# A change to a kernel

A Trainium2 kernel in raw Bass. Each change is traced through the code before it is run; then its result is given, and at the end why.

## The inputs

From the reference program:

~~~python
kernel_name = 'mk_hybrid_d1_jaxref_r8_39ab5f'
~~~

The reference program's inputs, by name, type and shape:

~~~text
L0_attn_a_content: float32 [4, 1024, 128]
L0_attn_a_Wq: float32 [128, 128]
L0_attn_a_Wk: float32 [128, 128]
L0_attn_a_Wv: float32 [128, 128]
L0_attn_b_w_qkv: float32 [384, 128]
L0_attn_b_w_out: float32 [128, 128]
L0_attn_b_b_out: float32 [128]
L0_ffn_router_w: float32 [128, 8]
L0_ffn_expert_bias: float32 [8]
L0_ffn_w1: float32 [8, 128, 128]
L0_ffn_w2: float32 [8, 128, 128]
L0_ffn_w3: float32 [8, 128, 128]
L0_ffn_sw1: float32 [128, 128]
L0_ffn_sw2: float32 [128, 128]
L0_ffn_sw3: float32 [128, 128]
~~~

## The kernel

This version passes the check below. Parts that the changes do not touch are left out, as marked.

~~~python
from contextlib import ExitStack
import numpy as np
import concourse.bass as bass
from concourse import mybir
F32 = mybir.dt.float32
BF16 = mybir.dt.bfloat16
F32R = mybir.dt.float32r
ALU = mybir.AluOpType
ACT = mybir.ActivationFunctionType
AX = mybir.AxisListType
P = 128
B = 4
S = 1024
D = 128
HD = 8
NG = 4
GH = 4
GR = GH * HD
NT = S // P
TILES = B * NT
CHUNK = 512
CT = CHUNK // P
CHUNKS = B * S // CHUNK
HALVES = S // CHUNK
E = 8
NE = E + 1
PRODUCTS = 3
ROWS = PRODUCTS * HD
MAXROW = ROWS
TILE_ROWS = 32
LIMBS = 2
SLOTS = 4
HEADS = NG * GH
EPS = 1e-5
SCALE = float(HD) ** -0.5
DMA = 16
GROUPS = B * NG
UNITS = NT * HALVES * 2
BLOCKS = HALVES * NT
EXPS = BLOCKS * GH
STEPS = GROUPS * UNITS
EXP_HEADS = (2, 3, 0, 1)
FFN_UNITS = HALVES * NE
LAYER_UNITS = B * FFN_UNITS
PROB_SLOTS = 4
E_BANKS = 3
WEIGH_LAG = 2
SUMS_AT = 6
A_LEAD = 44
B_LEAD = 96
B_RATE = 0.9
RELOAD = 10
LOADS = 2 * GH
ONE, TWO = "one bank", "two banks"
RING = {"turn": ONE, "v": ONE, "logits": ONE, "h1": ONE, "y": ONE, "exp": ONE, "oturn": ONE, "omix": ONE,
        "qk": TWO, "scores": TWO, "maxima": TWO, "sums": TWO, "h3": TWO}
class Buffers:
    pass
def heads_of(unit):
    pair = unit % 2
    return 2 * pair, 2 * pair + 1
def tile_half_of(unit):
    return divmod(unit % UNITS // 2, HALVES)
def group_of(n):
    return n // GROUPS, n % GROUPS // NG, n % NG
def masked_after(n):
    return n < GROUPS
# ... lines 68 to 78 left out
def diagonal(blk):
    return masked_after(blk // BLOCKS) and blk % BLOCKS % NT // CT == blk % BLOCKS // NT
def spread(work, first, last):
    out = {}
    for i, item in enumerate(work):
        out.setdefault(first + i * (last - first) // max(len(work), 1), []).append(item)
    return out
def normed(layer, c):
    return [("stats", layer, c), ("apply", layer, c)]
def projected(layer, c):
    uses = 2 if layer == 2 else 1
    return ([("turn", layer, c)] + [("qk", layer, c, use) for use in range(uses)]
            + [("v", layer, c), ("store", layer, c)])
def prepared(layer, c):
    return normed(layer, c) + [("turn", layer, c), ("logits", layer, c)]
def scores_of(unit):
    items = [("scores", unit)]
    if unit % UNITS == 1 and unit % STEPS > 1:
        items.append(("maxima", unit // UNITS - 1))
    if unit % STEPS == STEPS - 1:
        items.append(("maxima", unit // UNITS))
    return items
def attention(layer, lead, rate, side):
    base = layer * GROUPS
    at = {}
    for unit in range(lead, STEPS):
        n = unit // UNITS
        step = int((unit - lead) / rate)
        if n >= SLOTS and rate < 1:
            step = max(step, UNITS * (n - SLOTS + 1) + RELOAD)
        at.setdefault(step, []).append(unit)
    items = []
    for step in range(STEPS):
        blk, part = divmod(step + layer * STEPS, 2)
        n = blk // BLOCKS
        if step % UNITS == 0:
            following = n + SLOTS - 1
            if n > base and following < base + GROUPS:
                items.append(("load", following))
        for unit in at.get(step, ()):
            items += scores_of(unit + layer * STEPS)
        if step % UNITS == SUMS_AT and n > base:
            items.append(("sums", n - 1))
        items += side.get(step, [])
        for k in range(2):
            items.append(("exp", blk, part * 2 + k))
            whole = blk + 1 - WEIGH_LAG - base * BLOCKS
            if part and not k and whole > 0 and whole % NT == 0:
                items.append(("copy", *divmod(whole // NT - 1 + base * HALVES, HALVES)))
        if part and diagonal(blk):
            items.append(("mask", blk))
        if blk >= WEIGH_LAG + base * BLOCKS:
            items.append(("weigh", blk - WEIGH_LAG, part))
    last = (base + GROUPS) * BLOCKS
    for blk in range(last - WEIGH_LAG, last):
        items += [("weigh", blk, 0), ("weigh", blk, 1)]
    items += [("copy", base + GROUPS - 1, HALVES - 1), ("sums", base + GROUPS - 1)]
    return items
def feed_forward(layer, side):
    first = layer // 2 * LAYER_UNITS
    items = [("h1", first), ("h3", first)]
    for k in range(LAYER_UNITS):
        items += side.get(k, [])
        if k + 1 < LAYER_UNITS:
            items += [("h1", first + k + 1), ("h3", first + k + 1)]
        items.append(("y", first + k))
        if layer == 3 and k % NE == NE - 1:
            items.append(("out", k // NE))
    return items
def add_side(side, more):
    for at, items in more.items():
        side.setdefault(at, []).extend(items)
def make_plan():
    plan = []
    for c in range(4):
        plan += normed(0, c) + projected(0, c)
        if c == 1:
            plan += [("load", n) for n in range(SLOTS)] + [("wsplit",)]
    rest = [item for c in range(4, CHUNKS) for item in normed(0, c) + projected(0, c)]
    side = spread(rest, 0, A_LEAD - 4)
    for unit in range(A_LEAD):
        plan += scores_of(unit) + side.get(unit, [])
    side = {}
    for b in range(2):
        for h in range(HALVES):
            add_side(side, spread(prepared(1, b * HALVES + h), (b + 1) * NG * UNITS + SUMS_AT + 4 + 8 * h,
                                  (b + 1) * NG * UNITS + SUMS_AT + 12 + 8 * h))
    add_side(side, {STEPS - 30: [("chain", 1, 0)], STEPS - 20: [("chain", 1, 1)], 60: [("bweights",)]})
    plan += attention(0, A_LEAD, 1.0, side)
    side = {}
    for b in range(2, B):
        at = (b - 1) * FFN_UNITS
        for h in range(HALVES):
            add_side(side, spread(prepared(1, b * HALVES + h), at + 1 + 4 * h, at + 5 + 4 * h))
        add_side(side, {at + 11: [("chain", 1, b)]})
    late = []
    for c in range(CHUNKS):
        work = normed(2, c) + projected(2, c)
        at = (c + 1) * NE + 1
        if at + 6 < LAYER_UNITS:
            add_side(side, spread(work, at, at + 6))
        else:
            late += work
        if c == 1:
            add_side(side, {at + 7: [("load", GROUPS + n) for n in range(SLOTS)]})
    begin = 2 * NE + 14
    for unit in range(B_LEAD):
        at = begin + unit * (LAYER_UNITS - begin) // B_LEAD
        add_side(side, {at: scores_of(unit + STEPS)})
    plan += feed_forward(1, side)
    side = spread(late, 2, 42)
    for b in range(B - 1):
        begin = (b + 1) * NG * UNITS + SUMS_AT + 2
        mixing = [item for h in range(HALVES) for item in (("oturn", b * HALVES + h), ("omix", b * HALVES + h))]
        add_side(side, spread(mixing, begin, begin + 16))
        if b < 2:
            for h in range(HALVES):
                add_side(side, spread(prepared(3, b * HALVES + h), begin + 20 + 8 * h, begin + 28 + 8 * h))
    add_side(side, {STEPS - 30: [("chain", 3, 0)], STEPS - 20: [("chain", 3, 1)]})
    plan += attention(1, B_LEAD, B_RATE, side)
    side = {}
    add_side(side, spread([item for h in range(HALVES) for item in (("oturn", 6 + h), ("omix", 6 + h))], 2, 8))
    for b in range(2, B):
        at = (b - 1) * FFN_UNITS
        for h in range(HALVES):
            add_side(side, spread(prepared(3, b * HALVES + h), at + 1 + 4 * h, at + 5 + 4 * h))
        add_side(side, {at + 11: [("chain", 3, b)]})
    plan += feed_forward(3, side)
    return plan
class Counts:
    def __init__(self, plan):
        self.uses = {ONE: {}, TWO: {}}
        self.kind = {}
        for item in plan:
# ... lines 213 to 217 left out
        self.turns, self.scaled = {}, {}
        for item in plan:
# ... lines 220 to 224 left out
        for item in plan:
# ... lines 226 to 228 left out
    def use(self, *item):
        return self.uses[RING[item[0]]][item]
    def nth(self, *item):
        return self.kind[item[0]][item]
    def readers_of_turn(self, t):
        item = next(item for item, k in self.turns.items() if k == t)
        if item[0] == "oturn":
            return [("omix", item[1])]
        _, layer, c = item
        if layer % 2:
            return [("logits", layer, c)]
        return [("qk", layer, c, 1 if layer == 2 else 0), ("v", layer, c)]
def allocate(nc, ctx):
    m = Buffers()
    def sb(name, shape, dt=F32):
        return ctx.enter_context(nc.sbuf_tensor(name, shape, dt))
# ... lines 245 to 257 left out
    m.stats = sb("stats", [P, 2, CT, 6])
    m.mv = sb("mv", [P, 2, CT, 2])
    m.shifted = sb("shifted", [P, 2, CT])
    m.mean = sb("mean", [P, TILES])
    m.rstd = sb("rstd", [P, TILES])
    m.expo = sb("expo", [P, CT])
    m.xn = sb("xn", [P, 2, CHUNK])
    m.xt = sb("xt", [P, 2, CHUNK])
    m.x_hi, m.x_lo = (sb(name, [P, 2, S], F32R) for name in ("x_hi", "x_lo"))
    m.limbs = sb("limbs", [P, LIMBS, 2 * CHUNK], F32R)
    m.prod_c = sb("prod_c", [P, 2 * CHUNK])
    m.prod_s = sb("prod_s", [P, 2 * CHUNK])
# ... lines 270 to 288 left out
    m.logits = sb("logits", [P, 2, NT, E])
# ... lines 290 to 292 left out
    ps_one = ctx.enter_context(nc.psum_tensor("ps_one", [P, 2, CHUNK], F32))
    ps_two = ctx.enter_context(nc.psum_tensor("ps_two", [P, 2, 2 * CHUNK], F32))
    ps_sum = ctx.enter_context(nc.psum_tensor("ps_sum", [P, 2, CHUNK], F32))
# ... lines 296 to 298 left out
    m.qk_rows = nc.dram_tensor("qk_rows", (B, 2, PRODUCTS, P, S), F32R, kind="Internal").ap()
    return m
def signals(nc, ctx):
    s = Buffers()
    def sem(name):
        return ctx.enter_context(nc.semaphore(name))
    s.x_loaded = [sem(f"x_loaded{b}") for b in range(B)]
    s.a_weights, s.raw_weights, s.b_weights, s.other_weights = (
        sem(f"{k}_weights") for k in ("a", "raw", "b", "other"))
    s.cleared, s.constants, s.w_high, s.w_split = (sem(k) for k in ("cleared", "constants", "w_high", "w_split"))
    s.moments, s.stats_done, s.stats_kept, s.shifted, s.rstd_done, s.xn_done = (
        sem(k) for k in ("moments", "stats_done", "stats_kept", "shifted", "rstd_done", "xn_done"))
    s.filled = {ONE: sem("filled_one"), TWO: sem("filled_two")}
    s.freed = {ONE: sem("freed_one"), TWO: sem("freed_two")}
    s.x_low, s.product, s.rotated, s.high, s.low = (sem(k) for k in ("x_low", "product", "rotated", "high", "low"))
    s.stored = sem("stored")
    s.group_loaded = [sem(f"group_loaded{slot}") for slot in range(SLOTS)]
    s.combined, s.split, s.max_loaded = (sem(k) for k in ("combined", "split", "max_loaded"))
    s.masked, s.weighed, s.acc_copied, s.acc_cleared = (
        sem(k) for k in ("masked", "weighed", "acc_copied", "acc_cleared"))
    s.inverted, s.headed = (sem(k) for k in ("inverted", "headed"))
    s.silu_done, s.added = sem("silu_done"), sem("added")
    s.biased = sem("biased")
    s.step, s.exped, s.gated = (sem(k) for k in ("step", "exped", "gated"))
    s.put = sem("put")
    return s
def tile_cols(tile):
    return slice(tile * D, (tile + 1) * D)
def chunk_cols(c):
    return slice(c * CHUNK, (c + 1) * CHUNK)
def half_slot(c):
    return c // HALVES % 2, slice(c % HALVES * CHUNK, (c % HALVES + 1) * CHUNK)
def ffn_unit(k):
    c, e = divmod(k % LAYER_UNITS, NE)
    return 1 + k // LAYER_UNITS * 2, c, e
def sync_program(sp, m, s, a, out, plan, counts):
    def first_loads():
        def x_load(b):
            sp.dma_start(m.x[:, b * NT * D:(b + 1) * NT * D].rearrange("p (t d) -> p t d", d=D),
                         a["x"][b, :, :].rearrange("(t p) d -> p t d", p=P)).then_inc(s.x_loaded[b], DMA)
        x_load(0)
        for dst, src in ((m.w_q[:, 0, 0, :], a["a_wq"]), (m.w_q[:, 1, 0, :], a["a_wk"]), (m.w_v[:, :], a["a_wv"])):
            sp.dma_start(dst, src).then_inc(s.a_weights, DMA)
        for b in range(1, B):
            x_load(b)
        for n, (routed, shared) in enumerate((("w1", "sw1"), ("w3", "sw3"))):
            sp.dma_start(m.raw_w13[:, n, 0:E, :], a[routed].rearrange("e i o -> i e o")).then_inc(s.raw_weights, DMA)
            sp.dma_start(m.raw_w13[:, n, E, :], a[shared]).then_inc(s.raw_weights, DMA)
        sp.dma_start(m.w2[:, 0:E, :], a["w2"].rearrange("e i o -> i e o")).then_inc(s.other_weights, DMA)
        sp.dma_start(m.w2[:, E, :], a["sw2"]).then_inc(s.other_weights, DMA)
        for dst, src in ((m.w_out[:, :], a["b_wout"]), (m.b_out[:, :], a["b_bias"].partition_broadcast(P)),
                         (m.w_router[:, :], a["router"]), (m.e_bias[:, :], a["e_bias"].partition_broadcast(P))):
            sp.dma_start(dst, src).then_inc(s.other_weights, DMA)
    def b_weights():
        last = ("qk", 0, CHUNKS - 1, 0), ("v", 0, CHUNKS - 1)
        for item in last:
            sp.wait_ge(s.filled[RING[item[0]]], counts.use(*item) + 1)
        for dst, src in ((m.w_q[:, 0, 0, :], a["b_wq"]), (m.w_q[:, 1, 0, :], a["b_wk"]),
                         (m.w_q[:, 0, 1, :], a["b_wq_swapped"]), (m.w_q[:, 1, 1, :], a["b_wk_swapped"]),
                         (m.w_v[:, :], a["b_wv"]), (m.rope[:, :, :], a["rope"])):
            sp.dma_start(dst, src).then_inc(s.b_weights, DMA)
    def store(layer, c):
        b, h = divmod(c, HALVES)
        n = counts.nth("store", layer, c)
        for limb, done in ((0, s.high), (1, s.low)):
            sp.wait_ge(done, n + 1)
            for i, order in enumerate(((0, 0, 1), (0, 1, 0))):
                for row in range(PRODUCTS):
                    if order[row] == limb:
                        sp.dma_start(m.qk_rows[b, i, row, :, h * CHUNK:(h + 1) * CHUNK].bitcast(F32),
                                     m.limbs[:, limb, i * CHUNK:(i + 1) * CHUNK].bitcast(F32)).then_inc(s.stored, DMA)
    def load(n):
        layer, b, g = group_of(n)
        sp.wait_ge(s.stored, DMA * 2 * PRODUCTS * (counts.nth("store", layer * 2, b * HALVES + 1) + 1))
        if n >= SLOTS:
            last = ("exp", (n - SLOTS + 1) * BLOCKS - 1, GH - 1)
            sp.wait_ge(s.filled[ONE], counts.use(*last) + 1)
        for i, dst in enumerate((m.qx, m.kx)):
            for h in range(GH):
                sp.dma_start(dst[TILE_ROWS * h:TILE_ROWS * h + ROWS, n % SLOTS, :].bitcast(F32),
                             m.qk_rows[b, i, :, g * GR + h:(g + 1) * GR:GH, :].bitcast(F32)
                             ).then_inc(s.group_loaded[n % SLOTS], DMA)
    def load_maxima(n):
        for limb in range(LIMBS):
            sp.wait_ge(s.split, LIMBS * n + limb + 1)
            for h in range(GH):
                row = TILE_ROWS * h + MAXROW + limb
                sp.dma_start(m.qx[row:row + 1, n % SLOTS, :].bitcast(F32).rearrange("p (t q) -> p t q", q=P),
                             m.mlimbs[h * NT:(h + 1) * NT, limb, :].bitcast(F32)).then_inc(s.max_loaded, DMA)
    def store_out(c):
        b, h = divmod(c, HALVES)
        sp.wait_ge(s.added, counts.scaled[("y", LAYER_UNITS + (c + 1) * NE - 1)] + 1)
        rows = out[b, h * CHUNK:(h + 1) * CHUNK, :].rearrange("(t p) d -> p t d", p=P)
        sp.dma_start(rows, m.x[:, chunk_cols(c)].rearrange("p (t d) -> p t d", d=D)).then_inc(s.put, DMA)
    first_loads()
    for kind, *of in plan:
# ... lines 395 to 402 left out
        elif kind == "out":
            store_out(*of)
    sp.wait_ge(s.put, DMA * CHUNKS)
    sp.wait_ge(s.a_weights, DMA * 3)
    sp.wait_ge(s.b_weights, DMA * 6)
    sp.wait_ge(s.raw_weights, DMA * 4)
    sp.wait_ge(s.other_weights, DMA * 6)
def pool_program(pool, m, s, plan, counts):
    def clear():
# ... lines 412 to 426 left out
    def split_weights():
        pool.wait_ge(s.raw_weights, DMA * 4)
        for n in range(2):
            pool.tensor_scalar(m.w_hi[:, n, :, :], m.raw_w13[:, n, :, :], 1.0, 0.0, ALU.mult, ALU.add
                               ).then_inc(s.w_high, 1)
            pool.wait_ge(s.w_high, n + 1)
            pool.tensor_tensor(m.w_lo[:, n, :, :], m.raw_w13[:, n, :, :], m.w_hi[:, n, :, :].bitcast(F32),
                               ALU.subtract).then_inc(s.w_split, 1)
    def deviations(layer, c):
        i = counts.nth("stats", layer, c)
        pool.wait_ge(s.stats_kept, i + 1)
        if i >= 2:
            pool.wait_ge(s.rstd_done, i - 1)
        pool.tensor_scalar(m.shifted[:, i % 2, :], m.mv[:, i % 2, :, 1], EPS, 0.0, ALU.add, ALU.add
                           ).then_inc(s.shifted, 1)
        pool.wait_ge(s.shifted, i + 1)
        pool.tensor_tensor(m.rstd[:, c * CT:(c + 1) * CT], m.shifted[:, i % 2, :], m.expo[:, :], ALU.pow
                           ).then_inc(s.rstd_done, 1)
    def apply(layer, c):
        i = counts.nth("apply", layer, c)
        pool.wait_ge(s.rstd_done, counts.nth("stats", layer, c) + 1)
        if i >= 2:
            turned = [item for item in counts.turns if item[0] == "turn"][i - 2]
            pool.wait_ge(s.filled[ONE], counts.use(*turned) + 1)
        for t in range(CT):
            tile = c * CT + t
            last = pool.tensor_scalar(m.xn[:, i % 2, t * P:(t + 1) * P], m.x[:, tile_cols(tile)],
                                      m.mean[:, tile:tile + 1], m.rstd[:, tile:tile + 1], ALU.subtract, ALU.mult)
        last.then_inc(s.xn_done, 1)
    def low_of_x(layer, c):
        slot, cols = half_slot(c)
        t = counts.turns[("turn", layer, c)]
        pool.wait_ge(s.freed[ONE], counts.use("turn", layer, c) + 1)
        pool.tensor_tensor(m.x_lo[:, slot, cols], m.xt[:, t % 2, :], m.x_hi[:, slot, cols].bitcast(F32),
                           ALU.subtract).then_inc(s.x_low, 1)
    def rotate(layer, c):
        pool.wait_ge(s.product, c + 1)
        pool.tensor_tensor(m.prod_c[:, :], m.prod_c[:, :], m.prod_s[:, :], ALU.add).then_inc(s.rotated, 1)
        n = counts.nth("store", layer, c)
        pool.wait_ge(s.high, n + 1)
        pool.tensor_tensor(m.limbs[:, 1, :], m.prod_c[:, :], m.limbs[:, 0, :].bitcast(F32), ALU.subtract
                           ).then_inc(s.low, 1)
    def split_max(n):
        pool.wait_ge(s.freed[TWO], counts.use("maxima", n) + 1)
        if n:
            pool.wait_ge(s.max_loaded, DMA * LIMBS * GH * n)
        pool.tensor_scalar(m.mlimbs[:, 0, :], m.turned_max[:, :], 1.0, 0.0, ALU.mult, ALU.add).then_inc(s.split, 1)
        pool.wait_ge(s.split, LIMBS * n + 1)
        pool.tensor_tensor(m.mlimbs[:, 1, :], m.turned_max[:, :], m.mlimbs[:, 0, :].bitcast(F32), ALU.subtract
                           ).then_inc(s.split, 1)
    def mask(blk):
        d = counts.nth("mask", blk)
        pool.wait_ge(s.freed[ONE], counts.use("exp", blk, GH - 1) + 1)
        if d >= 2:
            earlier = [item for item in counts.kind["mask"]][d - 2][1]
            pool.wait_ge(s.weighed, earlier + 1)
        at = blk % CT * P
        pool.tensor_tensor(m.pdiag[:, d % 2, :, :], m.probs[:, blk % PROB_SLOTS, :, at:at + P],
                           m.causal[:, :].unsqueeze(1).to_broadcast([P, GH, P]), ALU.mult).then_inc(s.masked, 1)
    def add_heads(n):
        _, b, g = group_of(n)
        cols = m.x[:, b * NT * D:(b + 1) * NT * D].rearrange("p (t d) -> p t d", t=NT)[:, :, g * GR:(g + 1) * GR]
        pool.wait_ge(s.freed[TWO], counts.use("sums", n) + 1)
        pool.tensor_tensor(cols, cols, m.heads[:, :, :, :].rearrange("p t h d -> p t (h d)"), ALU.add
                           ).then_inc(s.headed, 1)
    def add_scaled(item, c):
        i = counts.scaled[item]
        x = m.x[:, chunk_cols(c)]
        pool.wait_ge(s.freed[ONE], counts.use(*item) + 1)
        if i:
            pool.wait_ge(s.added, i)
        pool.tensor_tensor(x, x, m.scaled[:, i % 2, :], ALU.add).then_inc(s.added, 1)
    def add_bias(c):
        x = m.x[:, chunk_cols(c)].rearrange("p (t d) -> p t d", d=D)
        pool.wait_ge(s.added, counts.scaled[("y", (c + 1) * NE - 1)] + 1)
        pool.wait_ge(s.other_weights, DMA * 6)
        pool.wait_ge(s.xn_done, counts.nth("apply", 2, c) + 1)
        pool.wait_ge(s.stats_kept, counts.nth("stats", 2, c) + 1)
        pool.tensor_tensor(x, x, m.b_out[:, :].unsqueeze(1).to_broadcast([P, CT, D]), ALU.add).then_inc(s.biased, 1)
    clear()
    for item in plan:
        kind, *of = item
        if kind == "wsplit":
            split_weights()
        elif kind == "stats":
            deviations(*of)
        elif kind == "apply":
            apply(*of)
            if of[0] == 2:
                add_bias(of[1])
        elif kind == "turn" and of[0] % 2:
            low_of_x(*of)
        elif kind == "qk" and of[2] == 1:
            rotate(*of[:2])
        elif kind == "maxima":
            split_max(*of)
        elif kind == "mask":
            mask(*of)
        elif kind == "sums" and masked_after(of[0]):
            add_heads(*of)
# ... lines 527 to 531 left out
def scalar_program(act, m, s, plan, counts):
    def take(item):
        count = counts.use(*item)
        act.wait_ge(s.filled[ONE], count + 1)
        return m.one[count % E_BANKS]
    def turn(item):
        bank = take(item)
        t = counts.turns[item]
        if t >= 2:
            for reader in counts.readers_of_turn(t - 2):
                act.wait_ge(s.filled[RING[reader[0]]], counts.use(*reader) + 1)
            done = [k for k in counts.turns if k[0] == "turn" and k[1] % 2 and counts.turns[k] <= t - 2]
            if done:
                act.wait_ge(s.x_low, len(done))
        if item[0] == "oturn" or item[1] % 2 == 0:
            act.activation(m.xt[:, t % 2, :], bank, ACT.Copy).then_inc(s.freed[ONE], 1)
            return
        layer, c = item[1:]
        act.activation(m.xt[:, t % 2, :], bank, ACT.Copy)
        slot, cols = half_slot(c)
        before = layer // 2 * LAYER_UNITS + (c // HALVES - 1) * FFN_UNITS - 1
        if before >= 0:
            act.wait_ge(s.filled[TWO], counts.use("h3", before) + 1)
        act.activation(m.x_hi[:, slot, cols], bank, ACT.Copy).then_inc(s.freed[ONE], 1)
    def high_limb(layer, c, use):
        n = counts.nth("store", layer, c)
        if n:
            act.wait_ge(s.stored, DMA * 2 * PRODUCTS * n)
        if layer == 0:
            count = counts.use("qk", layer, c, use)
            act.wait_ge(s.filled[TWO], count + 1)
            source = m.two[count % 2]
        else:
            act.wait_ge(s.rotated, c + 1)
            source = m.prod_c[:, :]
        act.activation(m.limbs[:, 0, :], source, ACT.Copy).then_inc(s.high, 1)
    def values(layer, c):
        bank = take(("v", layer, c)).rearrange("p (t n d h) -> p t n h d", t=CT, n=NG, h=GH)
        act.wait_ge(s.constants, 1)
        if layer == 2:
            act.wait_ge(s.weighed, GROUPS * BLOCKS)
        for n in range(NG):
            last = act.activation(m.vg[:, c * CT:(c + 1) * CT, n * GH:(n + 1) * GH, 0:HD], bank[:, :, n, :, :], ACT.Copy)
        last.then_inc(s.freed[ONE], 1)
# ... lines 576 to 584 left out
    def copy_sums(n, half):
        act.wait_ge(s.weighed, BLOCKS * n + NT * (half + 1))
        if n:
            act.wait_ge(s.filled[TWO], counts.use("sums", n - 1) + 1)
        act.activation(m.sums[:, half * CHUNK:(half + 1) * CHUNK], m.acc, ACT.Copy).then_inc(s.acc_copied, 1)
    def keep_logits(layer, c):
        bank = take(("logits", layer, c))
# ... lines 592 to 594 left out
        if chains:
            act.wait_ge(s.gated, counts.nth(*chains[-1]) + 1)
        act.activation(m.logits[:, b % 2, h * CT:(h + 1) * CT, :].rearrange("p t e -> p (t e)"), bank[:, 0:CT * E],
                       ACT.Copy).then_inc(s.freed[ONE], 1)
    def chain_exp(layer, b):
        i = counts.nth("chain", layer, b)
        act.wait_ge(s.step, CHAIN * i + 2)
        act.activation(m.room[:, 0, :, :], m.room[:, 0, :, :], ACT.Exp).then_inc(s.exped, 1)
    def gate_silu(k):
        bank = take(("h1", k))
        if k >= 2:
            act.wait_ge(s.freed[TWO], counts.use("h3", k - 2) + 1)
        act.activation(m.silu[:, k % 2, :], bank, ACT.Silu).then_inc(s.silu_done, 1)
        act.wait_ge(s.silu_done, k + 1)
        act.sem_inc(s.freed[ONE], 1)
    def scale(item):
        bank = take(item)
        layer, c, e = ffn_unit(item[1])
        i = counts.scaled[item]
        act.wait_ge(s.gated, counts.nth("chain", layer, c // HALVES) + 1)
        act.wait_ge(s.constants, 1)
        if i >= 2:
# ... lines 617 to 621 left out
    def mixed(item):
        bank = take(item)
        i = counts.scaled[item]
        if i >= 2:
            act.wait_ge(s.added, i - 1)
        act.activation(m.scaled[:, i % 2, :], bank, ACT.Copy).then_inc(s.freed[ONE], 1)
    for item in plan:
        kind, *of = item
        if kind in ("turn", "oturn"):
            turn(item)
        elif kind == "qk" and of[2] == (1 if of[0] == 2 else 0):
            high_limb(*of)
        elif kind == "v":
            values(*of)
        elif kind == "exp":
            exponent(*of)
        elif kind == "copy":
            copy_sums(*of)
# ... lines 640 to 649 left out
CHAIN = 19
def vector_program(dve, m, s, plan, counts):
    def take(item):
        count = counts.use(*item)
        dve.wait_ge(s.filled[TWO], count + 1)
        return m.two[count % 2]
    def statistics(layer, c):
        i = counts.nth("stats", layer, c)
        b = c // HALVES
        if layer == 0:
            dve.wait_ge(s.x_loaded[b], DMA)
        elif layer == 1:
            dve.wait_ge(s.headed, (b + 1) * NG)
        elif layer == 2:
            dve.wait_ge(s.added, counts.scaled[("y", (c + 1) * NE - 1)] + 1)
        else:
            dve.wait_ge(s.added, counts.scaled[("omix", c)] + 1)
        if i >= 2:
            dve.wait_ge(s.rstd_done, i - 1)
        for t in range(CT):
            dve.bn_stats(m.stats[:, i % 2, t, :], m.x[:, tile_cols(c * CT + t)]).then_inc(s.moments, 1)
        dve.wait_ge(s.moments, (i + 1) * CT)
        for t in range(CT):
            dve.bn_aggr(m.mv[:, i % 2, t, :], m.stats[:, i % 2, t, :]).then_inc(s.stats_done, 1)
        dve.wait_ge(s.stats_done, (i + 1) * CT)
        applied = [item for item in counts.kind["apply"] if item[2] == c and item[1] < layer]
        if applied:
            dve.wait_ge(s.xn_done, counts.nth(*applied[-1]) + 1)
        dve.tensor_copy(m.mean[:, c * CT:(c + 1) * CT], m.mv[:, i % 2, :, 0]).then_inc(s.stats_kept, 1)
    def low_limb(layer, c):
        ps = take(("qk", layer, c, 0))
        dve.wait_ge(s.high, counts.nth("store", layer, c) + 1)
        dve.tensor_tensor(m.limbs[:, 1, :], ps, m.limbs[:, 0, :].bitcast(F32), ALU.subtract).then_inc(s.low, 1)
        dve.wait_ge(s.low, counts.nth("store", layer, c) + 1)
        dve.sem_inc(s.freed[TWO], 1)
    def rope_product(layer, c, use):
        ps = take(("qk", layer, c, use))
        dve.wait_ge(s.b_weights, DMA * 6)
        n = counts.nth("store", layer, c)
        if c and use == 0:
            dve.wait_ge(s.low, n)
        if c and use:
            dve.wait_ge(s.rotated, c)
        h = c % HALVES
        table = m.rope[:, use, h * CHUNK:(h + 1) * CHUNK].unsqueeze(1).to_broadcast([P, 2, CHUNK])
        dst = m.prod_s if use else m.prod_c
        dve.tensor_tensor(dst[:, :].rearrange("p (i n) -> p i n", i=2), ps.rearrange("p (i n) -> p i n", i=2), table,
                          ALU.mult).then_inc(s.freed[TWO], 1)
        if use:
            dve.wait_ge(s.freed[TWO], counts.use("qk", layer, c, use) + 1)
            dve.sem_inc(s.product, 1)
    def take_max(unit):
        ps = take(("scores", unit))
        i, half = tile_half_of(unit)
        first = heads_of(unit)[0] * NT + i
        dve.tensor_reduce(m.negmax[:, unit // UNITS % 2, half, first:first + NT + 1:NT],
                          ps.rearrange("p (h k) -> p h k", h=2), AX.X, ALU.max, negate=True
                          ).then_inc(s.freed[TWO], 1)
    def combine(n):
        last = counts.use("scores", (n + 1) * UNITS - 1)
        dve.wait_ge(s.freed[TWO], last + 1)
        if n:
            dve.wait_ge(s.split, LIMBS * n)
        dve.tensor_tensor(m.lowest[:, :], m.negmax[:, n % 2, 0, :], m.negmax[:, n % 2, 1, :], ALU.min
                          ).then_inc(s.combined, 1)
    def copy_max(n):
        ps = take(("maxima", n))
        dve.tensor_copy(m.turned_max[:, :], ps[0:GH * NT, 0:P]).then_inc(s.freed[TWO], 1)
    def finish(n):
        ps = take(("sums", n))
        _, b, g = group_of(n)
        src = ps.rearrange("p (t h r) -> p t h r", t=NT, h=GH)
        dve.reciprocal(m.recip[:, :, :, :], src[:, :, :, HD:HD + 1]).then_inc(s.inverted, 1)
        dve.wait_ge(s.inverted, n + 1)
        if masked_after(n):
            if n:
                dve.wait_ge(s.headed, n)
            dst = m.heads[:, :, :, :]
        else:
            if b >= 2:
                dve.wait_ge(s.filled[ONE], counts.use("oturn", (b - 2) * HALVES + 1) + 1)
            dst = m.attn[:, b % 2, :].rearrange("p (t n h d) -> p t n h d", t=NT, n=NG, h=GH)[:, :, g, :, :]
        dve.tensor_tensor(dst, src[:, :, :, 0:HD], m.recip[:, :, :, :].to_broadcast([P, NT, GH, HD]), ALU.mult
                          ).then_inc(s.freed[TWO], 1)
    def gated_hidden(k):
        ps = take(("h3", k))
        dve.wait_ge(s.silu_done, k + 1)
        if k >= 2:
            dve.wait_ge(s.filled[ONE], counts.use("y", k - 2) + 1)
        dve.tensor_tensor(m.hid[:, k % 2, :], m.silu[:, k % 2, :], ps[:, 0:CHUNK], ALU.mult).then_inc(s.freed[TWO], 1)
    def chain(layer, b):
        i = counts.nth("chain", layer, b)
        logits = m.logits[:, b % 2, :, :]
        prob, sel, eq, hot, sel2, hot2 = (m.room[:, n, :, :] for n in range(6))
        small, rank = m.small, m.rank[:, :, :]
        done = [CHAIN * i]
        def wide(k):
            return small[:, k, :].unsqueeze(2).to_broadcast([P, NT, E])
        def then(ins):
            done[0] += 1
            ins.then_inc(s.step, 1)
            dve.wait_ge(s.step, done[0])
        last = ("logits", layer, b * HALVES + 1)
        dve.wait_ge(s.freed[ONE], counts.use(*last) + 1)
# ... lines 754 to 773 left out
        dve.sem_inc(s.gated, 1)
    dve.memset(m.acc, 0.0).then_inc(s.acc_cleared, 1)
    for item in plan:
        kind, *of = item
        if kind == "stats":
            statistics(*of)
        elif kind == "qk":
            if of[0] == 0:
                low_limb(*of[:2])
            else:
                rope_product(*of)
        elif kind == "scores":
            take_max(*of)
        elif kind == "maxima":
            combine(*of)
            copy_max(*of)
        elif kind == "sums":
            finish(*of)
        elif kind == "h3":
            gated_hidden(*of)
        elif kind == "chain":
            chain(*of)
def tensor_program(pe, m, s, plan, counts):
    def bank_of(item):
        count = counts.use(*item)
        if count >= E_BANKS:
            pe.wait_ge(s.freed[ONE], count - E_BANKS + 1)
        return m.one[count % E_BANKS]
    def slot_of(item):
        count = counts.use(*item)
        if count >= 2:
            pe.wait_ge(s.freed[TWO], count - 1)
        return m.two[count % 2]
    def turn(layer, c):
        i = counts.nth("apply", layer, c)
        pe.wait_ge(s.xn_done, i + 1)
        bank = bank_of(("turn", layer, c))
        for t in range(CT):
            last = pe.transpose(bank[:, t * P:(t + 1) * P], m.xn[:, i % 2, t * P:(t + 1) * P], m.ident[:, :])
        last.then_inc(s.filled[ONE], 1)
    def turn_heads(c):
        b, h = divmod(c, HALVES)
        pe.wait_ge(s.freed[TWO], counts.use("sums", GROUPS + (b + 1) * NG - 1) + 1)
        bank = bank_of(("oturn", c))
        for t in range(CT):
            tile = h * CT + t
            last = pe.transpose(bank[:, t * P:(t + 1) * P], m.attn[:, b % 2, tile * D:(tile + 1) * D], m.ident[:, :])
        last.then_inc(s.filled[ONE], 1)
    def queries_keys(layer, c, use):
        t = counts.turns[("turn", layer, c)]
        pe.wait_ge(s.freed[ONE], counts.use("turn", layer, c) + 1)
        pe.wait_ge(s.b_weights if layer else s.a_weights, DMA * (6 if layer else 3))
        slot = slot_of(("qk", layer, c, use))
        for i in range(2):
            last = pe.matmul(slot[:, i * CHUNK:(i + 1) * CHUNK], m.w_q[:, i, use, :], m.xt[:, t % 2, :],
                             start=True, stop=True)
        last.then_inc(s.filled[TWO], 1)
    def values(layer, c):
        t = counts.turns[("turn", layer, c)]
        bank = bank_of(("v", layer, c))
        for k in range(CT):
            last = pe.matmul(bank[:, k * D:(k + 1) * D], m.xt[:, t % 2, k * P:(k + 1) * P], m.w_v[:, :],
                             start=True, stop=True, skip_group_check=True)
        last.then_inc(s.filled[ONE], 1)
# ... lines 838 to 850 left out
    def turn_max(n):
        pe.wait_ge(s.combined, n + 1)
        slot = slot_of(("maxima", n))
        pe.transpose(slot[0:GH * NT, 0:P], m.lowest[:, :], m.ident[:, :]).then_inc(s.filled[TWO], 1)
    def turn_sums(n):
        pe.wait_ge(s.acc_copied, HALVES * (n + 1))
        slot = slot_of(("sums", n))
        for t in range(NT):
            last = pe.transpose(slot[:, t * P:(t + 1) * P], m.sums[:, t * P:(t + 1) * P], m.ident[:, :])
        last.then_inc(s.filled[TWO], 1)
# ... lines 861 to 863 left out
        rows = slice(TILE_ROWS * h, TILE_ROWS * h + MAXROW + LIMBS)
# ... lines 865 to 879 left out
        for k, (kind, q0, q1) in enumerate(pieces_of(n, j, half, part)):
# ... lines 881 to 900 left out
    def hidden(k, w, dst):
        layer, c, e = ffn_unit(k)
        slot, cols = half_slot(c)
        x_hi, x_lo = m.x_hi[:, slot, cols], m.x_lo[:, slot, cols]
        for i, (weights, x) in enumerate(((m.w_hi, x_hi), (m.w_hi, x_lo), (m.w_lo, x_hi))):
            last = pe.matmul(dst, weights[:, w, e, :], x, start=i == 0, stop=i == 2)
        return last
    def first_hidden(k):
        layer, c, e = ffn_unit(k)
        pe.wait_ge(s.x_low, counts.nth("logits", layer, c) + 1)
        pe.wait_ge(s.w_split, 2)
        hidden(k, 0, bank_of(("h1", k))).then_inc(s.filled[ONE], 1)
    def second_hidden(k):
        hidden(k, 1, slot_of(("h3", k))[:, 0:CHUNK]).then_inc(s.filled[TWO], 1)
# ... lines 915 to 923 left out
    def mix_heads(c):
        t = counts.turns[("oturn", c)]
        pe.wait_ge(s.freed[ONE], counts.use("oturn", c) + 1)
        bank = bank_of(("omix", c))
        for k in range(CT):
            last = pe.matmul(bank[:, k * D:(k + 1) * D], m.xt[:, t % 2, k * P:(k + 1) * P], m.w_out[:, :],
                             start=True, stop=True, skip_group_check=True)
        last.then_inc(s.filled[ONE], 1)
# ... lines 932 to 962 left out
    plan = make_plan()
    counts = Counts(plan)
# ... lines 965 to 969 left out
        def _(sp):
            sync_program(sp, m, s, a, out, plan, counts)
        @block.gpsimd
        def _(pool):
            pool_program(pool, m, s, plan, counts)
        @block.scalar
        def _(act):
            scalar_program(act, m, s, plan, counts)
        @block.vector
        def _(dve):
            vector_program(dve, m, s, plan, counts)
        @block.tensor
        def _(pe):
            tensor_program(pe, m, s, plan, counts)
# ... lines 984 to 998 left out
def _rope_tables():
    half = HD // 2
    inv = (1.0 / 10000.0 ** (np.arange(0, HD, 2, dtype=np.float32) / np.float32(HD))).astype(np.float32)
    angle = (np.arange(S, dtype=np.float32)[:, None] * inv[None, :]).astype(np.float32).astype(np.float64)
    cos, sin = np.cos(angle).T, np.sin(angle).T
    rows = np.stack([np.concatenate([cos, cos]), np.concatenate([-sin, sin])])
    rows = np.broadcast_to(rows[:, None, :, None, :], (2, NG, 2 * half, GH, S)).reshape(2, P, S)
    return np.ascontiguousarray(rows.transpose(1, 0, 2)).astype(np.float32)
def kernel(**inputs):
# ... lines 1008 to 1012 left out
    args = {k[3:]: nc.dram_tensor(k, v.shape, F32, kind="ExternalInput").ap() for k, v in arrays.items()}
    out = nc.dram_tensor("out_dram", (B, S, D), F32, kind="ExternalOutput").ap()
# ... lines 1015 to 1018 left out
~~~

## The check

Each version is built for the chip and then run in the instruction-level simulator with its race detector on. The run must end, and the outputs must be finite and agree with the reference within bounds. A version can fail by a data race, a semaphore race, a deadlock, NaN or inf, wrong values, a read of memory that it has not written, or a refusal by the build. The simulator fills memory that was never written with NaN and refuses most reads of bytes that still belong to an earlier tile.

## Change 1, to the kernel above

~~~diff
--- before.py
+++ after.py
@@ -51,6 +51,7 @@
 B_RATE = 0.9
 RELOAD = 10
 LOADS = 2 * GH
+STORES = 3
 ONE, TWO = "one bank", "two banks"
 RING = {"turn": ONE, "v": ONE, "logits": ONE, "h1": ONE, "y": ONE, "exp": ONE, "oturn": ONE, "omix": ONE,
         "qk": TWO, "scores": TWO, "maxima": TWO, "sums": TWO, "h3": TWO}
@@ -83,20 +84,29 @@
     for i, item in enumerate(work):
         out.setdefault(first + i * (last - first) // max(len(work), 1), []).append(item)
     return out
-def normed(layer, c):
-    return [("stats", layer, c), ("apply", layer, c)]
-def projected(layer, c):
-    uses = 2 if layer == 2 else 1
-    return ([("turn", layer, c)] + [("qk", layer, c, use) for use in range(uses)]
-            + [("v", layer, c), ("store", layer, c)])
-def prepared(layer, c):
-    return normed(layer, c) + [("turn", layer, c), ("logits", layer, c)]
+def staged(at, *stages):
+    out = {}
+    for later, item in stages:
+        out.setdefault(at + later, []).append(item)
+    return out
+def projected_a(c):
+    return [("stats", 0, c), ("apply", 0, c), ("turn", 0, c), ("qk", 0, c, 0),
+            ("v", 0, c), ("store", 0, c)]
+def projected_b(c, at, pace):
+    stages = (("stats", 2, c), ("apply", 2, c), None, ("turn", 2, c), ("qk", 2, c, 0), ("qk", 2, c, 1),
+              ("rotate", 2, c), ("v", 2, c), ("high", 2, c), ("low", 2, c), ("store", 2, c))
+    return staged(at, *((int(k * pace), item) for k, item in enumerate(stages) if item))
+def prepared(layer, c, at, pace):
+    stages = (("stats", layer, c), ("apply", layer, c), None, None, ("turn", layer, c), None, ("logits", layer, c))
+    return staged(at, *((int(k * pace), item) for k, item in enumerate(stages) if item))
+def mixed_heads(c, at):
+    return staged(at, (0, ("oturn", c)), (3, ("omix", c)))
 def scores_of(unit):
     items = [("scores", unit)]
     if unit % UNITS == 1 and unit % STEPS > 1:
         items.append(("maxima", unit // UNITS - 1))
-    if unit % STEPS == STEPS - 1:
-        items.append(("maxima", unit // UNITS))
+    if unit % UNITS == UNITS - 1:
+        items.append(("combine", unit // UNITS))
     return items
 def attention(layer, lead, rate, side):
     base = layer * GROUPS
@@ -107,6 +117,7 @@
         if n >= SLOTS and rate < 1:
             step = max(step, UNITS * (n - SLOTS + 1) + RELOAD)
         at.setdefault(step, []).append(unit)
+    add_side(side, {max(at) + 1: [("maxima", base + GROUPS - 1)]})
     items = []
     for step in range(STEPS):
         blk, part = divmod(step + layer * STEPS, 2)
@@ -150,59 +161,61 @@
         side.setdefault(at, []).extend(items)
 def make_plan():
     plan = []
-    for c in range(4):
-        plan += normed(0, c) + projected(0, c)
-        if c == 1:
-            plan += [("load", n) for n in range(SLOTS)] + [("wsplit",)]
-    rest = [item for c in range(4, CHUNKS) for item in normed(0, c) + projected(0, c)]
-    side = spread(rest, 0, A_LEAD - 4)
+    for c in range(2):
+        plan += projected_a(c)
+    plan += [("load", 0)]
+    rest = [("load", 1)]
+    for c in range(2, CHUNKS):
+        rest += projected_a(c)
+        rest += {2: [("load", 2)], 3: [("load", 3), ("wsplit",)]}.get(c, [])
+    side = spread(rest, 1, A_LEAD - 4)
     for unit in range(A_LEAD):
         plan += scores_of(unit) + side.get(unit, [])
-    side = {}
+    side = {60: [("bweights",)]}
     for b in range(2):
         for h in range(HALVES):
-            add_side(side, spread(prepared(1, b * HALVES + h), (b + 1) * NG * UNITS + SUMS_AT + 4 + 8 * h,
-                                  (b + 1) * NG * UNITS + SUMS_AT + 12 + 8 * h))
-    add_side(side, {STEPS - 30: [("chain", 1, 0)], STEPS - 20: [("chain", 1, 1)], 60: [("bweights",)]})
+            add_side(side, prepared(1, b * HALVES + h, (b + 1) * NG * UNITS + SUMS_AT + 5 + 4 * h, 2))
+    add_side(side, {STEPS - 30: [("chain", 1, 0)], STEPS - 20: [("chain", 1, 1)]})
     plan += attention(0, A_LEAD, 1.0, side)
     side = {}
     for b in range(2, B):
-        at = (b - 1) * FFN_UNITS
+        at = (b - 2) * FFN_UNITS
         for h in range(HALVES):
-            add_side(side, spread(prepared(1, b * HALVES + h), at + 1 + 4 * h, at + 5 + 4 * h))
-        add_side(side, {at + 11: [("chain", 1, b)]})
+            add_side(side, prepared(1, b * HALVES + h, at + 1 + 4 * h, 0.7))
+        add_side(side, {at + 12: [("chain", 1, b)]})
     late = []
     for c in range(CHUNKS):
-        work = normed(2, c) + projected(2, c)
         at = (c + 1) * NE + 1
-        if at + 6 < LAYER_UNITS:
-            add_side(side, spread(work, at, at + 6))
+        if at + 9 < LAYER_UNITS:
+            add_side(side, projected_b(c, at, 0.8))
         else:
-            late += work
+            late.append(c)
         if c == 1:
-            add_side(side, {at + 7: [("load", GROUPS + n) for n in range(SLOTS)]})
+            add_side(side, {at + 9: [("load", GROUPS + n) for n in range(SLOTS)]})
     begin = 2 * NE + 14
     for unit in range(B_LEAD):
         at = begin + unit * (LAYER_UNITS - begin) // B_LEAD
         add_side(side, {at: scores_of(unit + STEPS)})
     plan += feed_forward(1, side)
-    side = spread(late, 2, 42)
+    side = {}
+    for i, c in enumerate(late):
+        add_side(side, projected_b(c, 4 + 20 * i, 2))
     for b in range(B - 1):
-        begin = (b + 1) * NG * UNITS + SUMS_AT + 2
-        mixing = [item for h in range(HALVES) for item in (("oturn", b * HALVES + h), ("omix", b * HALVES + h))]
-        add_side(side, spread(mixing, begin, begin + 16))
-        if b < 2:
-            for h in range(HALVES):
-                add_side(side, spread(prepared(3, b * HALVES + h), begin + 20 + 8 * h, begin + 28 + 8 * h))
+        begin = (b + 1) * NG * UNITS + SUMS_AT + 4
+        for h in range(HALVES):
+            add_side(side, mixed_heads(b * HALVES + h, begin + 2 * h))
+            if b < 2:
+                add_side(side, prepared(3, b * HALVES + h, begin + 10 + 4 * h, 2))
     add_side(side, {STEPS - 30: [("chain", 3, 0)], STEPS - 20: [("chain", 3, 1)]})
     plan += attention(1, B_LEAD, B_RATE, side)
     side = {}
-    add_side(side, spread([item for h in range(HALVES) for item in (("oturn", 6 + h), ("omix", 6 + h))], 2, 8))
+    for h in range(HALVES):
+        add_side(side, mixed_heads(6 + h, 2 + h))
     for b in range(2, B):
-        at = (b - 1) * FFN_UNITS
+        at = (b - 2) * FFN_UNITS + (8 if b == 3 else 0)
         for h in range(HALVES):
-            add_side(side, spread(prepared(3, b * HALVES + h), at + 1 + 4 * h, at + 5 + 4 * h))
-        add_side(side, {at + 11: [("chain", 3, b)]})
+            add_side(side, prepared(3, b * HALVES + h, at + 1 + 4 * h, 0.7))
+        add_side(side, {at + 12: [("chain", 3, b)]})
     plan += feed_forward(3, side)
     return plan
 class Counts:
@@ -302,6 +315,7 @@
     s = Buffers()
     def sem(name):
         return ctx.enter_context(nc.semaphore(name))
+    s.x_first = [sem(f"x_first{h}") for h in range(HALVES)]
     s.x_loaded = [sem(f"x_loaded{b}") for b in range(B)]
     s.a_weights, s.raw_weights, s.b_weights, s.other_weights = (
         sem(f"{k}_weights") for k in ("a", "raw", "b", "other"))
@@ -311,7 +325,7 @@
     s.filled = {ONE: sem("filled_one"), TWO: sem("filled_two")}
     s.freed = {ONE: sem("freed_one"), TWO: sem("freed_two")}
     s.x_low, s.product, s.rotated, s.high, s.low = (sem(k) for k in ("x_low", "product", "rotated", "high", "low"))
-    s.stored = sem("stored")
+    s.stored = [sem(f"stored{h}") for h in range(HALVES)]
     s.group_loaded = [sem(f"group_loaded{slot}") for slot in range(SLOTS)]
     s.combined, s.split, s.max_loaded = (sem(k) for k in ("combined", "split", "max_loaded"))
     s.masked, s.weighed, s.acc_copied, s.acc_cleared = (
@@ -326,8 +340,14 @@
     return slice(tile * D, (tile + 1) * D)
 def chunk_cols(c):
     return slice(c * CHUNK, (c + 1) * CHUNK)
+def limb_slot(m, layer, c):
+    if layer == 0 and c % 2:
+        return tuple(buf[:, :].bitcast(F32R) for buf in (m.prod_c, m.prod_s))
+    return m.limbs[:, 0, :], m.limbs[:, 1, :]
 def half_slot(c):
     return c // HALVES % 2, slice(c % HALVES * CHUNK, (c % HALVES + 1) * CHUNK)
+def early(layer, c):
+    return layer == 0 and c < 4
 def ffn_unit(k):
     c, e = divmod(k % LAYER_UNITS, NE)
     return 1 + k // LAYER_UNITS * 2, c, e
@@ -336,7 +356,10 @@
         def x_load(b):
             sp.dma_start(m.x[:, b * NT * D:(b + 1) * NT * D].rearrange("p (t d) -> p t d", d=D),
                          a["x"][b, :, :].rearrange("(t p) d -> p t d", p=P)).then_inc(s.x_loaded[b], DMA)
-        x_load(0)
+        for h in range(HALVES):
+            sp.dma_start(m.x[:, chunk_cols(h)].rearrange("p (t d) -> p t d", d=D),
+                         a["x"][0, h * CHUNK:(h + 1) * CHUNK, :].rearrange("(t p) d -> p t d", p=P)
+                         ).then_inc(s.x_first[h], DMA)
         for dst, src in ((m.w_q[:, 0, 0, :], a["a_wq"]), (m.w_q[:, 1, 0, :], a["a_wk"]), (m.w_v[:, :], a["a_wv"])):
             sp.dma_start(dst, src).then_inc(s.a_weights, DMA)
         for b in range(1, B):
@@ -360,16 +383,17 @@
     def store(layer, c):
         b, h = divmod(c, HALVES)
         n = counts.nth("store", layer, c)
-        for limb, done in ((0, s.high), (1, s.low)):
-            sp.wait_ge(done, n + 1)
-            for i, order in enumerate(((0, 0, 1), (0, 1, 0))):
-                for row in range(PRODUCTS):
-                    if order[row] == limb:
-                        sp.dma_start(m.qk_rows[b, i, row, :, h * CHUNK:(h + 1) * CHUNK].bitcast(F32),
-                                     m.limbs[:, limb, i * CHUNK:(i + 1) * CHUNK].bitcast(F32)).then_inc(s.stored, DMA)
+        rows = m.qk_rows[b].rearrange("c r p s -> (c r) p s")[:, :, h * CHUNK:(h + 1) * CHUNK].bitcast(F32)
+        high, low = (limb.bitcast(F32).rearrange("p (c s) -> p c s", c=2) for limb in limb_slot(m, layer, c))
+        sp.wait_ge(s.high, n + 1)
+        for r in (slice(0, 4, 3), slice(1, 6, 4)):
+            sp.dma_start(rows[r].rearrange("k p s -> p k s"), high).then_inc(s.stored[h], DMA)
+        sp.wait_ge(s.low, n + 1)
+        sp.dma_start(rows[2:5:2].rearrange("k p s -> p k s"), low).then_inc(s.stored[h], DMA)
     def load(n):
         layer, b, g = group_of(n)
-        sp.wait_ge(s.stored, DMA * 2 * PRODUCTS * (counts.nth("store", layer * 2, b * HALVES + 1) + 1))
+        for h in range(HALVES):
+            sp.wait_ge(s.stored[h], DMA * STORES * (counts.nth("store", layer * 2, b * HALVES + h) // HALVES + 1))
         if n >= SLOTS:
             last = ("exp", (n - SLOTS + 1) * BLOCKS - 1, GH - 1)
             sp.wait_ge(s.filled[ONE], counts.use(*last) + 1)
@@ -462,6 +486,7 @@
     def rotate(layer, c):
         pool.wait_ge(s.product, c + 1)
         pool.tensor_tensor(m.prod_c[:, :], m.prod_c[:, :], m.prod_s[:, :], ALU.add).then_inc(s.rotated, 1)
+    def low_limb(layer, c):
         n = counts.nth("store", layer, c)
         pool.wait_ge(s.high, n + 1)
         pool.tensor_tensor(m.limbs[:, 1, :], m.prod_c[:, :], m.limbs[:, 0, :].bitcast(F32), ALU.subtract
@@ -510,14 +535,16 @@
             split_weights()
         elif kind == "stats":
             deviations(*of)
-        elif kind == "apply":
+        elif kind == "apply" and not early(*of):
             apply(*of)
             if of[0] == 2:
                 add_bias(of[1])
         elif kind == "turn" and of[0] % 2:
             low_of_x(*of)
-        elif kind == "qk" and of[2] == 1:
-            rotate(*of[:2])
+        elif kind == "rotate":
+            rotate(*of)
+        elif kind == "low":
+            low_limb(*of)
         elif kind == "maxima":
             split_max(*of)
         elif kind == "mask":
@@ -553,18 +580,19 @@
         if before >= 0:
             act.wait_ge(s.filled[TWO], counts.use("h3", before) + 1)
         act.activation(m.x_hi[:, slot, cols], bank, ACT.Copy).then_inc(s.freed[ONE], 1)
-    def high_limb(layer, c, use):
+    def high_limb(layer, c):
         n = counts.nth("store", layer, c)
-        if n:
-            act.wait_ge(s.stored, DMA * 2 * PRODUCTS * n)
+        held = n - 2 if layer == 0 else n - 1
+        if held >= 0:
+            act.wait_ge(s.stored[held % HALVES], DMA * STORES * (held // HALVES + 1))
         if layer == 0:
-            count = counts.use("qk", layer, c, use)
+            count = counts.use("qk", layer, c, 0)
             act.wait_ge(s.filled[TWO], count + 1)
             source = m.two[count % 2]
         else:
             act.wait_ge(s.rotated, c + 1)
             source = m.prod_c[:, :]
-        act.activation(m.limbs[:, 0, :], source, ACT.Copy).then_inc(s.high, 1)
+        act.activation(limb_slot(m, layer, c)[0], source, ACT.Copy).then_inc(s.high, 1)
     def values(layer, c):
         bank = take(("v", layer, c)).rearrange("p (t n d h) -> p t n h d", t=CT, n=NG, h=GH)
         act.wait_ge(s.constants, 1)
@@ -629,8 +657,8 @@
         kind, *of = item
         if kind in ("turn", "oturn"):
             turn(item)
-        elif kind == "qk" and of[2] == (1 if of[0] == 2 else 0):
-            high_limb(*of)
+        elif kind == "high" or (kind == "qk" and of[0] == 0):
+            high_limb(*of[:2])
         elif kind == "v":
             values(*of)
         elif kind == "exp":
@@ -657,7 +685,7 @@
         i = counts.nth("stats", layer, c)
         b = c // HALVES
         if layer == 0:
-            dve.wait_ge(s.x_loaded[b], DMA)
+            dve.wait_ge(s.x_loaded[b] if b else s.x_first[c], DMA)
         elif layer == 1:
             dve.wait_ge(s.headed, (b + 1) * NG)
         elif layer == 2:
@@ -679,15 +707,19 @@
     def low_limb(layer, c):
         ps = take(("qk", layer, c, 0))
         dve.wait_ge(s.high, counts.nth("store", layer, c) + 1)
-        dve.tensor_tensor(m.limbs[:, 1, :], ps, m.limbs[:, 0, :].bitcast(F32), ALU.subtract).then_inc(s.low, 1)
+        high, low = limb_slot(m, layer, c)
+        dve.tensor_tensor(low, ps, high.bitcast(F32), ALU.subtract).then_inc(s.low, 1)
         dve.wait_ge(s.low, counts.nth("store", layer, c) + 1)
         dve.sem_inc(s.freed[TWO], 1)
     def rope_product(layer, c, use):
         ps = take(("qk", layer, c, use))
         dve.wait_ge(s.b_weights, DMA * 6)
         n = counts.nth("store", layer, c)
-        if c and use == 0:
+        if use == 0:
             dve.wait_ge(s.low, n)
+            if c == 0:
+                for h in range(HALVES):
+                    dve.wait_ge(s.stored[h], DMA * STORES * n // HALVES)
         if c and use:
             dve.wait_ge(s.rotated, c)
         h = c % HALVES
@@ -712,6 +744,17 @@
             dve.wait_ge(s.split, LIMBS * n)
         dve.tensor_tensor(m.lowest[:, :], m.negmax[:, n % 2, 0, :], m.negmax[:, n % 2, 1, :], ALU.min
                           ).then_inc(s.combined, 1)
+    def apply(layer, c):
+        i = counts.nth("apply", layer, c)
+        dve.wait_ge(s.rstd_done, counts.nth("stats", layer, c) + 1)
+        if i >= 2:
+            turned = [item for item in counts.turns if item[0] == "turn"][i - 2]
+            dve.wait_ge(s.filled[ONE], counts.use(*turned) + 1)
+        for t in range(CT):
+            tile = c * CT + t
+            last = dve.tensor_scalar(m.xn[:, i % 2, t * P:(t + 1) * P], m.x[:, tile_cols(tile)],
+                                     m.mean[:, tile:tile + 1], m.rstd[:, tile:tile + 1], ALU.subtract, ALU.mult)
+        last.then_inc(s.xn_done, 1)
     def copy_max(n):
         ps = take(("maxima", n))
         dve.tensor_copy(m.turned_max[:, :], ps[0:GH * NT, 0:P]).then_inc(s.freed[TWO], 1)
@@ -777,15 +820,17 @@
         kind, *of = item
         if kind == "stats":
             statistics(*of)
+        elif kind == "apply" and early(*of):
+            apply(*of)
+        elif kind == "qk" and of[0] == 0:
+            low_limb(*of[:2])
         elif kind == "qk":
-            if of[0] == 0:
-                low_limb(*of[:2])
-            else:
-                rope_product(*of)
+            rope_product(*of)
         elif kind == "scores":
             take_max(*of)
+        elif kind == "combine":
+            combine(*of)
         elif kind == "maxima":
-            combine(*of)
             copy_max(*of)
         elif kind == "sums":
             finish(*of)
~~~

### Trace

1. The hunks in order.
 - `STORES = 3`: a new constant.
 - The plan helpers `staged`, `projected_a`, `projected_b`, `prepared` and `mixed_heads` replace `normed`/`projected`. `combine` becomes its own item, emitted at unit 31 of a group.
 - `attention`: the last `maxima` goes to `max(at) + 1`.
 - `make_plan`: layer 0 order; chunks of b = 2, 3 now start at `(b - 2) * FFN_UNITS` instead of `(b - 1) * FFN_UNITS`; late chunks and head mixing are spread differently.
 - `signals`: `x_first[h]`, and `stored` split into two.
 - `limb_slot`: odd layer-0 chunks use `prod_c`/`prod_s` for their limbs. `early` marks layer 0, c < 4.
 - sync: x of batch 0 in two DMAs; three store DMAs per chunk; `load` waits on both `stored[h]`.
 - Pool: `rotate` and `low_limb` separated; early `apply` skipped.
 - Scalar: `high_limb` waits on `stored[held % 2]`.
 - Vector: `x_first`, `limb_slot`, new `stored` waits in `rope_product`, early `apply`, separate `combine`.

2. Store rows. The old orders give high limbs to flat rows 0, 1 (i = 0) and 3, 5 (i = 1), and low limbs to 2 and 4. The new slices are `slice(0, 4, 3)` = 0, 3; `slice(1, 6, 4)` = 1, 5; `2:5:2` = 2, 4. Each pair is in order i = 0, 1, matching `"p (c s) -> p c s"`. Both sides are [128, 2, 512] with the partition first and a contiguous last dim. The values are right.

3. Can a `stored[h]` wait be met by the wrong increments? Each store adds 3 * 16 = 48. In layer 0 store n follows `high` n+1, and `high_limb` waits `stored[n % 2]` for store n-2, e.g. n = 2: `stored[0] >= 48`; n = 7: held = 5, `stored[1] >= 144`. So one store is in flight per semaphore. At n = 8, held = 7 waits `stored[1] >= 192`. Store 6 on `stored[0]` is covered by `rope_product` for c = 0, which waits both for 16*3*8//2 = 192 before `product`, then `rotated`, then `high`. For n = 9, held = 8 waits `stored[0] >= 240`. The Trainium skill warns about DMAs sharing a semaphore; here every wait asks for the total of all issued DMAs. Closed.

4. Do the `prod_c`/`prod_s` limbs clash with rope products? The first writer in layer 2 is `rope_product(2, 0, 0)`, after `s.low >= 8` and both `stored` at 192, so every reading DMA has landed. Later, `dve.wait_ge(s.low, n)` covers Pool's read of `prod_c`, and Scalar's read precedes it since Pool waits `high`. `s.low` passes from Vector to Pool behind that same wait. Closed.

5. Early `apply` on Vector. It reads `rstd` after `rstd_done`; `mean` is behind `stats_kept`, which Pool waited for before that `rstd`. `xn_done` gets 4 increments from Vector, then Pool's fifth. Pool's `apply(0, 4)` waits `rstd_done >= 5`, which needs `stats_kept >= 5`, raised by a later Vector instruction than `apply(0, 3)`; the Trainium skill calls the Vector queue strict FIFO. Slot 0 of `xn` is guarded by `filled[ONE]` of turn 2. Operands are all SBUF and F32, legal for Vector.

6. `combine`/`maxima`. `combine(n)` at unit 31 waits `split >= 2n`, whose producer `maxima` n-1 was emitted at unit 1 of group n. The last `maxima` lands at step 468 in layer 0 (unit 511 at step 467) and at 462 in layer 1 (int(415/0.9) = 461), both before group 15's exps at step 480. No cycle.

7. Layer 0 chunks of b = 0, 1 into `prepared(1, ...)`. For b = 0, `stats` is at 4*32+6+5 = 139, after `("sums", 3)` at 134, which produces the fourth `headed`. `before` for c = 0..3 is -19 or -1, so no wait on h3 exists. Fine.

8. Moved work in `feed_forward(1, side)`. For b = 2, `at = 0`. With h = 0, `prepared(1, 4, 1, 0.7)` gives stats and apply at step 1, `turn` at 1 + int(2.8) = 3, and `logits` at 1 + int(4.2) = 5. Which slot does `turn(1, 4)` overwrite? `half_slot(4)` is 4//2%2 = slot 0, that of batch 0, whose hidden units are k = 0..17. Scalar's `turn` has
 `before = layer // 2 * LAYER_UNITS + (c // HALVES - 1) * FFN_UNITS - 1`
 = 0 + 1*18 - 1 = 17, and then
 `act.wait_ge(s.filled[TWO], counts.use("h3", before) + 1)`.
 So Scalar waits at plan step 3 for `h3` of unit 17.

9. When is `h3` 17 issued? `feed_forward` puts `h3` k+1 at step k, so it stands in step 16. In the old plan the turn stood at step 19 or later, so the wait pointed backwards; now it points forwards. Can Tensor run ahead to step 16 without Scalar? Let u be the one-bank use of `turn(1, 4)`. Scalar frees uses up to u-1 and then stands before the increment for u, because that increment is on the `x_hi` activation after the wait. After the turn, step 3 issues `h1` 4 (use u+1) and `y` 3 (u+2). Step 4 then wants `h1` 5 (u+3), where
 `pe.wait_ge(s.freed[ONE], count - E_BANKS + 1)`
 asks for u+1 frees, i.e. the turn's own. In this stretch `freed[ONE]` is raised only by Scalar's queue.

10. Could something else meet the waits? `filled[TWO]` is raised only by Tensor in plan order, one per use, and uses between step 4 and step 16 are themselves behind Tensor's stall. `gate_silu(4)` stands behind the blocked turn on Scalar, so `hid` for unit 4 is missing too, which may stop Tensor even sooner at `y`. Lines 915 to 923 and `scale` are partly left out, but they could only add waits; the cycle rests on printed lines. It is: Scalar `turn(1, 4)` → `h3` 17 → Tensor's `h1` 5 → `freed[ONE]` from `turn(1, 4)`.

11. Remaining places. b = 3 has `at = 18`, with its turn at step 21 and `before` = 35, issued at step 34: the same forward wait. Layer 3 repeats both: b = 2 turns at step 3 with `before` = 89, i.e. local unit 17; b = 3 with `at = 26` turns at 29 for local unit 35. For layer 2, c = 6, 7 are late, at steps 4 and 24 of the next attention. Their stores are at 24 and 44, well before the group 28 load at step 9*32 = 288. `("load", GROUPS + n)` at step 28 follows store c = 1 at 27.

12. Weighing. The store split and the limb aliasing close at the waits of steps 3 and 4, and early `apply` closes at `rstd_done`. The forward wait of steps 8 to 10 is independent of timing, so it is met on every schedule, after attention of layer 0 and a few feed-forward units. No race was found ahead of it. The forecast is a deadlock.

Verdict before the run: it deadlocks (chance of passing: 3 in 100).

### Result

The version deadlocked.

~~~text
DeadlockException: Deadlock detected!
simulate(): machine quiescent with 19 timeline(s) still parked — deadlock:
  Core 0: ACT waits for PE, PE waits for ACT.
  Core 0: ACT is stuck at I-4918 (Activation, kernel.py:582): filled_two (Sem121) is 557 and must be >= 572. PE I-20625 (Matmult, kernel.py:951) would add 1, but comes 5 instructions after I-20619, where PE is stuck; 698 more instructions would add to it.
  Core 0: PE is stuck at I-20619 (Matmult, kernel.py:951): freed_one (Sem122) is 1055 and must be >= 1056. ACT I-4918 (Activation, kernel.py:582) would
~~~

## Trying a fix

Steps 8 to 10 found it: ACT's `filled_two` 572 is the `h3` 17 wait, stopped at 557; PE's `freed_one` 1056, held at 1055, is the turn's own free. Step 11's places share the slip. Moving each turn behind that `h3` preserves the slot guard.

~~~diff
--- before.py
+++ after.py
@@ -180,5 +180,5 @@
     side = {}
     for b in range(2, B):
-        at = (b - 2) * FFN_UNITS
+        at = (b - 1) * FFN_UNITS
         for h in range(HALVES):
             add_side(side, prepared(1, b * HALVES + h, at + 1 + 4 * h, 0.7))
@@ -213,5 +213,5 @@
         add_side(side, mixed_heads(6 + h, 2 + h))
     for b in range(2, B):
-        at = (b - 2) * FFN_UNITS + (8 if b == 3 else 0)
+        at = (b - 1) * FFN_UNITS
         for h in range(HALVES):
             add_side(side, prepared(3, b * HALVES + h, at + 1 + 4 * h, 0.7))
~~~

The first turns move to steps 21 and 39, after `h3` 17 at step 16 and `h3` 35 at step 34. Chains at 30 and 48 precede units 36 and 54; keeping the extra 8 would put the last at 56, too late. Applies and turns now coincide with layer 2's at 19, 21, 37 and 39, but in matching order. Left-out lines and later, unreached work remain the risk. Chance of passing: 88 in 100.

The patched version passed the check.

The run confirms that the deadlock is gone; the patched version was not run on a chip. Both hunks take back the earlier start of these chunks, while staged items, split stores and early `apply` stay. In each layer the first turn of b = 2 stands at step 21, though this wait would allow step 17. The layer 3 hunk mends the same forward wait; neither hunk was tested alone. No further printed place needs mending.

## Why change 1 failed

The rule comes from the code: an in-order engine must not wait for work that its own later increment gates. Before the change, `at = (b - 1) * FFN_UNITS` protected these lines, because it put each such turn after the `h3` it waits for. A chip would hang too, since these are ordinary semaphore waits on in-order queues; the Trainium skill's hang page names unsatisfiable waits as a cause.

The trace in hindsight. The verdict was right, by the real cause. Steps 8 to 10 decided it.

Step 3 is false where it says "every wait asks for the total of all issued DMAs". `load(4)` asks for 48 * 2 = 96 on each `stored[h]`, when all eight stores, 192 on each semaphore, already precede it in the plan. The conclusion holds because `high_limb` waits for store n - 2 (n - 1 in layer 2) before store n can start, and before store 8 `rope_product` for c = 0 waits for both `stored[h]`, which covers store 6.

Step 10 is also wrong that the missing `hid` of unit 4 may stop Tensor "even sooner at `y`". In step 4 `feed_forward` puts h1 5 and h3 5 before y 4, and y 3 needs only unit 3, whose `gate_silu` comes before the turn on Scalar. So Tensor stops at h1 5 first.

The further forward waits of step 11 (b = 3, layer 3) were not reached in the failing version; the patched version has none of them. Its pass also clears the store split, the limb aliasing and the early `apply`, in the simulator only.

To carry over. When a plan item shared by several in-order engines is moved earlier, recompute the plan position of each event it waits for. If the producer now comes later, check whether that producer, or work ahead of it on its own engine, needs a bank or an increment that this item has yet to give.
